# Start-up loads of the router, shared-expert and output-projection weights: issuing queue, order and completion semaphores

A Trainium2 kernel in raw Bass, reviewed for correctness before it was run.

## The reference

~~~python
import numpy as np
import jax
import jax.numpy as jnp
def _softmax(x, axis=-1):
    return jax.nn.softmax(x, axis=axis)
def _gelu(x):
    return jax.nn.gelu(x, approximate=True)
def _silu(x):
    return jax.nn.silu(x)
def _sigmoid(x):
    return jax.nn.sigmoid(x)
def _layernorm(x, axis=-1, eps=1e-05):
    m = jnp.mean(x, axis=axis, keepdims=True)
    v = jnp.var(x, axis=axis, keepdims=True)
    return (x - m) / jnp.sqrt(v + eps)
def _scatter_add(tgt, idx, src, axis=0):
    return tgt.at[idx].add(src)
def _segment_sum(src, seg, n):
    return jax.ops.segment_sum(src, seg, n)
kernel_name = 'mk_seq_postln_d1_jaxref_r8_47a452'
def setup_inputs(seed: int=0):
    np.random.seed(seed)
    _w = jnp.asarray
    def _L0_attn_setup():
        import jax, jax.numpy as jnp
        import numpy as np
        B, L, HID = (2, 512, 256)
        H, D = (16, HID // 16)
        C = 64
        LOWR = 16
        GLN = 16.0
        EPS = 1e-05
        def _gla_forward(x, Wq, Wk, Wv, Wg1, Wg2, bg2, Wgate, norm_w, Wo):
            Bx, Lx, _ = x.shape
            NC = Lx // C
            scale = D ** (-0.5)
            def heads(y):
                return y.reshape(Bx, Lx, H, D).transpose(0, 2, 1, 3)
            q = heads(x @ Wq)
            k = heads(x @ Wk)
            v = heads(x @ Wv)
            gk = heads(jax.nn.log_sigmoid(x @ Wg1 @ Wg2 + bg2) / GLN)
            def chunked(y):
                return y.reshape(Bx, H, NC, C, D).transpose(2, 0, 1, 3, 4)
            qc, kc, vc = (chunked(q), chunked(k), chunked(v))
            Gc = jnp.cumsum(chunked(gk), axis=3)
            tril = jnp.tril(jnp.ones((C, C), bool))
            S0 = jnp.zeros((Bx, H, D, D), jnp.float32)
            def step(S, inp):
                Q, K, V, G = inp
                Gbase = G[:, :, 0]
                qg = Q * scale * jnp.exp(G)
                o_inter = jnp.einsum('bhld,bhdv->bhlv', qg, S)
                Qh = Q * jnp.exp(G - Gbase[:, :, None]) * scale
                Kh = K * jnp.exp(Gbase[:, :, None] - G)
                A = jnp.einsum('bhld,bhsd->bhls', Qh, Kh)
                A = jnp.where(tril, A, 0.0)
                o_intra = jnp.einsum('bhls,bhsv->bhlv', A, V)
                glast = G[:, :, -1]
                Ks = K * jnp.exp(glast[:, :, None] - G)
                S_new = S * jnp.exp(glast)[..., None] + jnp.einsum('bhld,bhlv->bhdv', Ks, V)
                return (S_new, o_inter + o_intra)
            S_final, o_chunks = jax.lax.scan(step, S0, (qc, kc, vc, Gc))
            o = o_chunks.transpose(1, 3, 0, 2, 4).reshape(Bx, Lx, H, D)
            o = o_chunks.transpose(1, 2, 0, 3, 4).reshape(Bx, H, Lx, D).transpose(0, 2, 1, 3)
            o = o * jax.lax.rsqrt(jnp.mean(o * o, axis=-1, keepdims=True) + EPS) * norm_w
            o = o.reshape(Bx, Lx, HID)
            g = x @ Wgate
            o = o * (g * jax.nn.sigmoid(g))
            return (o @ Wo, S_final)
        def _reference_tuple_inner(x, Wq, Wk, Wv, Wg1, Wg2, bg2, Wgate, norm_w, Wo):
            return _gla_forward(x, Wq, Wk, Wv, Wg1, Wg2, bg2, Wgate, norm_w, Wo)
        key = jax.random.key(seed)
        ks = jax.random.split(key, 10)
        s = lambda fan_in: 1.0 / np.sqrt(fan_in)
        return {'x': jax.random.normal(ks[0], (B, L, HID), jnp.float32), 'Wq': jax.random.normal(ks[1], (HID, HID), jnp.float32) * s(HID), 'Wk': jax.random.normal(ks[2], (HID, HID), jnp.float32) * s(HID), 'Wv': jax.random.normal(ks[3], (HID, HID), jnp.float32) * s(HID), 'Wg1': jax.random.normal(ks[4], (HID, LOWR), jnp.float32) * s(HID), 'Wg2': jax.random.normal(ks[5], (LOWR, HID), jnp.float32) * s(LOWR), 'bg2': jax.random.normal(ks[6], (HID,), jnp.float32) * 0.1, 'Wgate': jax.random.normal(ks[7], (HID, HID), jnp.float32) * s(HID), 'norm_w': jnp.ones((D,), jnp.float32), 'Wo': jax.random.normal(ks[8], (HID, HID), jnp.float32) * s(HID)}
    _L0_attn_in = _L0_attn_setup()
    def _L0_ffn_setup():
        import jax, jax.numpy as jnp
        import numpy as np
        E = 64
        K = 6
        CAP = 64
        SCALE = 1.0
        H = 256
        I = 96
        SI = I * 2
        B, S = (2, 128)
        def _moe(x, gate_w, gate_up_proj, down_proj, shared_gate_w, shared_up_w, shared_down_w):
            b, s, h = x.shape
            T = b * s
            xf = x.reshape(T, h)
            scores = jax.nn.softmax(xf @ gate_w.T, axis=-1)
            topk_w, topk_idx = jax.lax.top_k(scores, K)
            topk_w = topk_w * SCALE
            flat_e = topk_idx.reshape(-1)
            order = jnp.argsort(flat_e)
            sorted_e = flat_e[order]
            sorted_tok = (order // K).astype(jnp.int32)
            sorted_w = topk_w.reshape(-1)[order]
            counts = jnp.zeros((E,), jnp.int32).at[flat_e].add(1)
            offsets = jnp.cumsum(counts) - counts
            pos = jnp.arange(T * K, dtype=jnp.int32) - offsets[sorted_e]
            buf_tok = jnp.full((E, CAP), T, jnp.int32).at[sorted_e, pos].set(sorted_tok, mode='drop')
            buf_w = jnp.zeros((E, CAP), x.dtype).at[sorted_e, pos].set(sorted_w, mode='drop')
            xp = jnp.concatenate([xf, jnp.zeros((1, h), x.dtype)], axis=0)
            gx = xp[buf_tok]
            gu = jnp.einsum('ech,ehi->eci', gx, gate_up_proj)
            g, u = jnp.split(gu, 2, axis=-1)
            hid = jax.nn.silu(g) * u
            eo = jnp.einsum('eci,eih->ech', hid, down_proj) * buf_w[..., None]
            routed = jnp.zeros((T + 1, h), x.dtype).at[buf_tok.reshape(-1)].add(eo.reshape(-1, h))[:T]
            shared = jax.nn.silu(xf @ shared_gate_w.T) * (xf @ shared_up_w.T) @ shared_down_w.T
            return (routed + shared).reshape(b, s, h)
        key = jax.random.key(seed)
        ks = jax.random.split(key, 7)
        x = jax.random.normal(ks[0], (B, S, H), jnp.float32)
        gate_w = jax.random.normal(ks[1], (E, H), jnp.float32) * 0.02
        gate_up_proj = jax.random.normal(ks[2], (E, H, 2 * I), jnp.float32) * 0.02
        down_proj = jax.random.normal(ks[3], (E, I, H), jnp.float32) * 0.02
        shared_gate_w = jax.random.normal(ks[4], (SI, H), jnp.float32) * 0.02
        shared_up_w = jax.random.normal(ks[5], (SI, H), jnp.float32) * 0.02
        shared_down_w = jax.random.normal(ks[6], (H, SI), jnp.float32) * 0.02
        return dict(x=x, gate_w=gate_w, gate_up_proj=gate_up_proj, down_proj=down_proj, shared_gate_w=shared_gate_w, shared_up_w=shared_up_w, shared_down_w=shared_down_w)
    _L0_ffn_in = _L0_ffn_setup()
    _d = {'L0_attn_x': _L0_attn_in['x'], 'L0_attn_Wq': _L0_attn_in['Wq'], 'L0_attn_Wk': _L0_attn_in['Wk'], 'L0_attn_Wv': _L0_attn_in['Wv'], 'L0_attn_Wg1': _L0_attn_in['Wg1'], 'L0_attn_Wg2': _L0_attn_in['Wg2'], 'L0_attn_bg2': _L0_attn_in['bg2'], 'L0_attn_Wgate': _L0_attn_in['Wgate'], 'L0_attn_norm_w': _L0_attn_in['norm_w'], 'L0_attn_Wo': _L0_attn_in['Wo'], 'L0_ffn_gate_w': _L0_ffn_in['gate_w'], 'L0_ffn_gate_up_proj': _L0_ffn_in['gate_up_proj'], 'L0_ffn_down_proj': _L0_ffn_in['down_proj'], 'L0_ffn_shared_gate_w': _L0_ffn_in['shared_gate_w'], 'L0_ffn_shared_up_w': _L0_ffn_in['shared_up_w'], 'L0_ffn_shared_down_w': _L0_ffn_in['shared_down_w']}
    _x0 = _d['L0_attn_x']
    _d['L0_attn_x'] = jax.random.normal(jax.random.fold_in(jax.random.key(seed), 1), (2, 512, 256), dtype=_x0.dtype)
    del _x0
    return _d
def reference(L0_attn_x, L0_attn_Wq, L0_attn_Wk, L0_attn_Wv, L0_attn_Wg1, L0_attn_Wg2, L0_attn_bg2, L0_attn_Wgate, L0_attn_norm_w, L0_attn_Wo, L0_ffn_gate_w, L0_ffn_gate_up_proj, L0_ffn_down_proj, L0_ffn_shared_gate_w, L0_ffn_shared_up_w, L0_ffn_shared_down_w):
    def _L0_attn_ref(x, Wq, Wk, Wv, Wg1, Wg2, bg2, Wgate, norm_w, Wo):
        import jax, jax.numpy as jnp
        import numpy as np
        B, L, HID = (2, 512, 256)
        H, D = (16, HID // 16)
        C = 64
        LOWR = 16
        GLN = 16.0
        EPS = 1e-05
        def _gla_forward(x, Wq, Wk, Wv, Wg1, Wg2, bg2, Wgate, norm_w, Wo):
            Bx, Lx, _ = x.shape
            NC = Lx // C
            scale = D ** (-0.5)
            def heads(y):
                return y.reshape(Bx, Lx, H, D).transpose(0, 2, 1, 3)
            q = heads(x @ Wq)
            k = heads(x @ Wk)
            v = heads(x @ Wv)
            gk = heads(jax.nn.log_sigmoid(x @ Wg1 @ Wg2 + bg2) / GLN)
            def chunked(y):
                return y.reshape(Bx, H, NC, C, D).transpose(2, 0, 1, 3, 4)
            qc, kc, vc = (chunked(q), chunked(k), chunked(v))
            Gc = jnp.cumsum(chunked(gk), axis=3)
            tril = jnp.tril(jnp.ones((C, C), bool))
            S0 = jnp.zeros((Bx, H, D, D), jnp.float32)
            def step(S, inp):
                Q, K, V, G = inp
                Gbase = G[:, :, 0]
                qg = Q * scale * jnp.exp(G)
                o_inter = jnp.einsum('bhld,bhdv->bhlv', qg, S)
                Qh = Q * jnp.exp(G - Gbase[:, :, None]) * scale
                Kh = K * jnp.exp(Gbase[:, :, None] - G)
                A = jnp.einsum('bhld,bhsd->bhls', Qh, Kh)
                A = jnp.where(tril, A, 0.0)
                o_intra = jnp.einsum('bhls,bhsv->bhlv', A, V)
                glast = G[:, :, -1]
                Ks = K * jnp.exp(glast[:, :, None] - G)
                S_new = S * jnp.exp(glast)[..., None] + jnp.einsum('bhld,bhlv->bhdv', Ks, V)
                return (S_new, o_inter + o_intra)
            S_final, o_chunks = jax.lax.scan(step, S0, (qc, kc, vc, Gc))
            o = o_chunks.transpose(1, 3, 0, 2, 4).reshape(Bx, Lx, H, D)
            o = o_chunks.transpose(1, 2, 0, 3, 4).reshape(Bx, H, Lx, D).transpose(0, 2, 1, 3)
            o = o * jax.lax.rsqrt(jnp.mean(o * o, axis=-1, keepdims=True) + EPS) * norm_w
            o = o.reshape(Bx, Lx, HID)
            g = x @ Wgate
            o = o * (g * jax.nn.sigmoid(g))
            return (o @ Wo, S_final)
        def _reference_tuple_inner(x, Wq, Wk, Wv, Wg1, Wg2, bg2, Wgate, norm_w, Wo):
            return _gla_forward(x, Wq, Wk, Wv, Wg1, Wg2, bg2, Wgate, norm_w, Wo)
        return _reference_tuple_inner(x, Wq, Wk, Wv, Wg1, Wg2, bg2, Wgate, norm_w, Wo)[0]
    def _L0_ffn_ref(x, gate_w, gate_up_proj, down_proj, shared_gate_w, shared_up_w, shared_down_w):
        import jax, jax.numpy as jnp
        import numpy as np
        E = 64
        K = 6
        CAP = 64
        SCALE = 1.0
        H = 256
        I = 96
        SI = I * 2
        B, S = (2, 128)
        def _moe(x, gate_w, gate_up_proj, down_proj, shared_gate_w, shared_up_w, shared_down_w):
            b, s, h = x.shape
            T = b * s
            xf = x.reshape(T, h)
            scores = jax.nn.softmax(xf @ gate_w.T, axis=-1)
            topk_w, topk_idx = jax.lax.top_k(scores, K)
            topk_w = topk_w * SCALE
            flat_e = topk_idx.reshape(-1)
            order = jnp.argsort(flat_e)
            sorted_e = flat_e[order]
            sorted_tok = (order // K).astype(jnp.int32)
            sorted_w = topk_w.reshape(-1)[order]
            counts = jnp.zeros((E,), jnp.int32).at[flat_e].add(1)
            offsets = jnp.cumsum(counts) - counts
            pos = jnp.arange(T * K, dtype=jnp.int32) - offsets[sorted_e]
            buf_tok = jnp.full((E, CAP), T, jnp.int32).at[sorted_e, pos].set(sorted_tok, mode='drop')
            buf_w = jnp.zeros((E, CAP), x.dtype).at[sorted_e, pos].set(sorted_w, mode='drop')
            xp = jnp.concatenate([xf, jnp.zeros((1, h), x.dtype)], axis=0)
            gx = xp[buf_tok]
            gu = jnp.einsum('ech,ehi->eci', gx, gate_up_proj)
            g, u = jnp.split(gu, 2, axis=-1)
            hid = jax.nn.silu(g) * u
            eo = jnp.einsum('eci,eih->ech', hid, down_proj) * buf_w[..., None]
            routed = jnp.zeros((T + 1, h), x.dtype).at[buf_tok.reshape(-1)].add(eo.reshape(-1, h))[:T]
            shared = jax.nn.silu(xf @ shared_gate_w.T) * (xf @ shared_up_w.T) @ shared_down_w.T
            return (routed + shared).reshape(b, s, h)
        return _moe(x, gate_w, gate_up_proj, down_proj, shared_gate_w, shared_up_w, shared_down_w)
    x = L0_attn_x
    x = _layernorm(x + _L0_attn_ref(x, L0_attn_Wq, L0_attn_Wk, L0_attn_Wv, L0_attn_Wg1, L0_attn_Wg2, L0_attn_bg2, L0_attn_Wgate, L0_attn_norm_w, L0_attn_Wo), axis=-1)
    x = _layernorm(x + _L0_ffn_ref(x, L0_ffn_gate_w, L0_ffn_gate_up_proj, L0_ffn_down_proj, L0_ffn_shared_gate_w, L0_ffn_shared_up_w, L0_ffn_shared_down_w), axis=-1)
    return x
_drawn_inputs = setup_inputs
def setup_inputs(seed=0):
    import zlib
    import numpy as np
    out = dict(_drawn_inputs(seed))
    spreads = {'L0_attn_norm_w': (1.0, 0.2)}
    factors = {'L0_ffn_gate_w': 8.0,
     'L0_ffn_gate_up_proj': 8.0,
     'L0_ffn_down_proj': 8.0,
     'L0_ffn_shared_gate_w': 3.925,
     'L0_ffn_shared_up_w': 3.885,
     'L0_ffn_shared_down_w': 3.876}
    for name, (base, spread) in spreads.items():
        noise = np.random.default_rng([zlib.crc32(name.encode()), seed]).standard_normal(out[name].shape)
        drawn = base * np.exp(spread * noise) if base else spread * noise
        out[name] = jnp.asarray(drawn.astype(out[name].dtype))
    for name, factor in factors.items():
        out[name] = (out[name] * factor).astype(out[name].dtype)
    return out
~~~

## The kernel before

This version passed the check below.

Parts that the change does not touch are left out, as marked.

~~~python
from contextlib import ExitStack
import numpy as np
import concourse.bass as bass
import concourse.mybir as mybir
F32 = mybir.dt.float32
U32 = mybir.dt.uint32
I32 = mybir.dt.int32
ALU = mybir.AluOpType
ACT = mybir.ActivationFunctionType
AX = mybir.AxisListType
P = 128
B, L, HID = 2, 512, 256
T = B * L
NT = T // P
TPB = L // P
KC = HID // P
H, D = 16, 16
C = 64
LOWR = 16
GLN = 16.0
EPS = 1e-5
E, K, CAP = 64, 6, 64
I = 96
SI = 192
SM = SI // I
NP = E // 2
ROW = HID + 3 * K
WCOL, ICOL, DCOL = HID, HID + K, HID + 2 * K
NOWHERE = 8192
RING = 12
GXR = 6
HEAD, TAIL = 4, 6
RING_FIRST, RING_END = HEAD - 2, NP - TAIL + 1
FIRST = RING_FIRST + RING
EXTRA = NP - RING_END
C_ID, C_BLK, C_TRI, C_ONE, C_CAUS, C_SCAN, C_EI, C_D, C_ECOL, C_PAR, C_EPS, C_END = np.cumsum(
# ... lines 37 to 59 left out
def build(nc, consts, x, Wq, Wk, Wv, Wg1, Wg2, bg2, Wgate, norm_w, Wo, gate_w, gup, down, sg_w, su_w, sd_w, out):
    slots = nc.dram_tensor("slot_rows", [E * CAP, ROW], F32, kind="Internal").ap()
    parts = nc.dram_tensor("choice_rows", [T * K, HID], F32, kind="Internal").ap()
    x_rows = x.rearrange("b (t p) h -> (b t) p h", p=P)
    out_rows = out.rearrange("b (t p) h -> (b t) p h", p=P)
    with ExitStack() as ctx:
        def sb(name, shape, dt=F32):
            return ctx.enter_context(nc.sbuf_tensor(name, shape, dt))
        def ps(name, shape):
            return ctx.enter_context(nc.psum_tensor(name, shape, F32))
        def sem(name):
            return ctx.enter_context(nc.semaphore(name))
        def views(region, *shapes):
            at, out = 0, []
            for shape in shapes:
                n, axes = int(np.prod(shape)), "abc"[:len(shape)]
                v = region[:, at:at + n]
                if len(shape) > 1:
                    v = v.rearrange(f"p ({' '.join(axes)}) -> p {' '.join(axes)}", **dict(zip(axes, shape)))
                out.append(v)
                at += n
            return out
        cst = sb("cst", [P, C_END])
        ident, blk, tri, ones = (cst[:, a:a + P] for a in (C_ID, C_BLK, C_TRI, C_ONE))
        caus = cst[:, C_CAUS:C_CAUS + C].bitcast(I32)
        scan_keep = cst[:, C_SCAN:C_SCAN + KC * P]
        eiota = cst[:, C_EI:C_EI + E]
        eps_col = cst[:, C_EPS:C_EPS + 1]
        wgu_r = sb("wgu_r", [P, FIRST + EXTRA, 2 * KC, 2 * I])
        wdn_r = sb("wdn_r", [P, FIRST + EXTRA, 2, HID])
# ... lines 90 to 93 left out
        Vbd, Vz = V2[:2], V2[2:]
        wg, wo = (sb(n, [P, KC, HID]) for n in ("wg", "wo"))
        wg1 = sb("wg1", [P, KC, LOWR])
        wg2 = sb("wg2", [LOWR + 1, HID])
        nw_col = sb("nw_col", [P, 1])
        raw_g = sb("raw_g", [E, HID])
        raw_s = [sb(n, [I, SM, HID]) for n in ("raw_sg", "raw_su")]
        raw_d = sb("raw_d", [P, KC, SI])
        gwT = sb("gwT", [P, KC, E])
        sT = [sb(n, [P, KC, SI]) for n in ("sgT", "suT")]
# ... lines 104 to 116 left out
        EQ = sb("EQ", [P, KC * P])
        EK = sb("EK", [P, KC * P])
# ... lines 119 to 140 left out
        rstd = sb("rstd", [P, 1])
        x1s = [sb(f"x1s{b}", [P, HID]) for b in range(2)]
        x1T = sb("x1T", [P, KC, P])
        x1_all = sb("x1_all", [P, NT, HID])
        rows = [sb(f"rows{b}", [P, ROW]) for b in range(2)]
        idx_f = sb("idx_f", [P, K])
        x1T_all = sb("x1T_all", [P, NT, KC * P])
        lg = sb("lg", [P, E])
        mx8 = sb("mx8", [P, 8])
        ix8 = sb("ix8", [P, 8], U32)
        nmx = sb("nmx", [P, 1])
        e64 = sb("e64", [P, E])
        e8 = sb("e8", [P, 8])
        esum = sb("esum", [P, 1])
        erec = sb("erec", [P, 1])
        oh = sb("oh", [P, K, E])
        sel = sb("sel", [P, E])
        sel_acc = sb("sel_acc", [P, E])
        pm = sb("pm", [P, K, E])
        pos = sb("pos", [P, K])
        over = sb("over", [P, K])
        slot_f = sb("slot_f", [P, K])
        slot_u = [sb(f"slot_u{b}", [P, K], U32) for b in range(2)]
        filler = sb("filler", [P, 2, ROW])
        zeros = sb("zeros", [P, 3 * HID])
        gxT = Sst[:, 0:2, :]
        sg = Sst[:, 2, 0:2 * I].rearrange("p (a n) -> p a n", a=2)
        hid = Sst[:, 3, 0:2 * I].rearrange("p (a n) -> p a n", a=2)
        hidT = Sst[0:I, 4, :].rearrange("p (a t) -> p a t", a=2)
        junk = sb("junk", [P, K])
        wsel = sb("wsel", [P, GXR])
        dsel = sb("dsel", [P, GXR])
        dest = [sb(f"dest{b}", [P, 1], U32) for b in range(GXR)]
        eo = [soft[:, b // 2, b % 2 * HID:(b % 2 + 1) * HID] for b in range(GXR)]
        sh_g = [sb(f"sh_g{b}", [I, SM, P]) for b in range(2)]
        sh_h = [sb(f"sh_h{b}", [I, SM, P]) for b in range(2)]
        base = x1_all
        cin = [wgu_r[:, 2 * m:2 * m + 2, :, :].rearrange("p a b n -> p (a b n)") for m in range(NT)]
        half_sum = [x1T_all[:, b * K // 2:(b + 1) * K // 2, :].rearrange("p a n -> p (a n)") for b in range(2)]
        bnf = sb("bnf", [P, 6])
        mvf = sb("mvf", [P, 2])
        vf_ln = sb("vf_ln", [P, 1])
        rstdf = sb("rstdf", [P, 1])
        res = [Sst[:, m, :] for m in range(NT)]
        tA, tB, QK, VO, PX, X7 = (ps(n, [P, 512]) for n in ("tA", "tB", "QK", "VO", "PX", "X7"))
        SC = ps("SC", [P, 4, 4 * C])
        SCb = SC[:, :, :].rearrange("p (b u) n -> p b (u n)", b=2)
        OG = VO
        XTb, GUb, DNb = (tA, tB), (QK, VO), (PX, X7)
        HTb = (SC[:, 0, :], SC[:, 2, :])
        SHb = (QK, tB)
        SDb = CSb = (SC[:, 0, :], SC[:, 2, :])
        s = {}
        for n in ("ident cst w_low w_val w_gate w_qk raw nw xall fill zero pre prefilled wo_ready low1 "
                  "rawT rawE xTp xT lowp low Vp V zp qk absd expd lnd gk Dc ex ab kh qh kbd khTp Kt sc am fc Pp T0 T1 U "
                  "og sq sigm qbd ms msl rs sgt on of oTp oT Wop y mv vs vl rst x1 x1Tp x1T x1c x1Tc lgp lg mx ix nmx es idx oh "
                  "sel wr cum acc pm pos sf slot xrow rec "
                  "xtp xt gu sig hid hTp hT dn ev wd dsel dest "
                  "sgp sil shh sdp base hsum csp bnf mvf vfl rsf res").split():
            s[n] = sem("s_" + n)
        d_xin = [sem(f"d_xin{b}") for b in range(2)]
        d_scat = [sem(f"d_scat{b}") for b in range(2)]
        d_w = [sem(f"d_w{k}") for k in range(FIRST + EXTRA)]
        d_gx = [sem(f"d_gx{k}") for k in range(GXR)]
        d_put = [sem(f"d_put{k}") for k in range(GXR)]
        d_cin = [sem(f"d_cin{m}") for m in range(NT)]
        d_out = sem("d_out")
        EARLY = range(0, 5)
        LATE = range(5, NT)
        NRAW = 5 * 16
        def half(m, par, per):
            return (m + (1 if par else 2)) * (per // 2)
        def run_tiles(eng, body):
            for i in range(-2, 2):
                body(i, i % 2)
            with eng.Fori(1, NT // 2 - 1) as h:
                body(h * 2, 0)
                body(h * 2 + 1, 1)
            for i in range(NT - 2, NT + 2):
                body(i, i % 2)
        def run_pairs(eng, body):
            for k in range(HEAD):
                body(k, k, 0)
            with eng.Fori(0, (NP + 2 - HEAD - TAIL) // RING) as h:
                for k in range(HEAD, HEAD + RING):
                    body(h * RING + k, k, h)
            for p in range(NP + 2 - TAIL, NP + 2):
                body(p, p, 0)
        def run_shared(eng, body, tiles):
            for m in range(tiles.start, tiles.stop + 1):
                body(m, m < tiles.stop, m > tiles.start)
        def slot_loads(k, h):
            return h * (16 * RING // GXR) + (k // GXR + 1) * 16
        def put_done(k, h):
            return h * (16 * RING // GXR) + (k // GXR + 2) * 16
        def weight_loads(k, h):
            return h * 32 + ((k - RING_FIRST) // RING + 1) * 32 if RING_FIRST <= k < RING_END else 32
        block = ctx.enter_context(nc.Block())
        @block.sync
        def _(sp):
            def load_x(m, par):
                sp.dma_start(x_in[par][:, :], x_rows[m]).then_inc(d_xin[par], 16)
            def load_weight(t, w, n):
                sp.dma_start(t[:, :, :], w.rearrange("(c p) n -> p c n", p=P)).then_inc(s[n], 16)
            sp.dma_start(ident, consts[:, C_ID:C_ID + P]).then_inc(s["ident"], 16)
            load_x(0, 0)
            load_weight(wg1, Wg1, "w_low")
            load_weight(wg, Wgate, "w_gate")
            sp.dma_start(wg2[0:LOWR, :], Wg2).then_inc(s["w_gate"], 16)
            sp.dma_start(wg2[LOWR:LOWR + 1, :], bg2.rearrange("(a n) -> a n", a=1)).then_inc(s["w_gate"], 16)
            sp.dma_start(cst[:, C_ID + P:C_END], consts[:, C_ID + P:C_END]).then_inc(s["cst"], 16)
            load_weight(wq, Wq, "w_qk")
            load_weight(wk, Wk, "w_qk")
            load_weight(wv, Wv, "w_val")
            load_x(1, 1)
            sp.wait_ge(s["xTp"], 1)
            load_x(2, 0)
            sp.dma_start(x_all[:, :, :], x_rows.rearrange("t p h -> p t h")).then_inc(s["xall"], 16)
            for h in range(P // D):
                sp.dma_start(nw_col[h * D:(h + 1) * D, :], norm_w.rearrange("(d a) -> d a", a=1)).then_inc(s["nw"], 16)
            sp.wait_ge(s["xTp"], 2)
            load_x(3, 1)
            sp.wait_ge(s["fill"], 2)
            sp.dma_start(slots.rearrange("(p a) n -> p a n", p=P),
                          filler[:, 0:1, :].to_broadcast([P, E * CAP // P, ROW])).then_inc(s["prefilled"], 16)
            def load_weights(q):
                at = weight_place(q)
                sp.dma_start(wgu_r[:, at, :, :], gup[2 * q:2 * q + 2].rearrange("e (c p) n -> p (e c) n", p=P))\
                    .then_inc(d_w[at], 16)
                sp.dma_start(wdn_r[0:I, at, :, :], down[2 * q:2 * q + 2].rearrange("e p n -> p e n")).then_inc(d_w[at], 16)
            def load_slots(p):
                sp.dma_start(gx[:, p % GXR, :], slots[p * P:(p + 1) * P]).then_inc(d_gx[p % GXR], 16)
            for m in range(4, NT + 3):
                if m < NT:
                    sp.wait_ge(s["xTp"], m - 1)
                    load_x(m, m % 2)
                else:
                    sp.wait_ge(s["y"], m - 5)
                for q in range(2 * m - 8, 2 * m - 6):
                    load_weights(q)
            sp.wait_ge(s["og"], NT)
            for q in range(RING_END, NP):
                load_weights(q)
            for par in range(2):
                sp.wait_ge(d_scat[par], half(NT - 2 + par, par, K * 16))
            for p in range(GXR):
                load_slots(p)
            q = FIRST
            for p in range(GXR, NP):
                sp.wait_ge(s["xtp"], p - GXR + 1)
                sp.wait_ge(s["dsel"], p - GXR + 1)
                load_slots(p)
                if q < RING_END and p >= FIRST - 3 + (q - FIRST) * 3 // 2:
                    sp.wait_ge(s["dn"], q - RING + 1)
                    load_weights(q)
                    q += 1
            for k in range(GXR):
                sp.wait_ge(d_put[k], 16 * (1 + len(range(k, NP, GXR))))
            for m in range(NT):
                sp.dma_start(cin[m], parts[m * P * K:(m + 1) * P * K].rearrange("(p k) h -> p (k h)", k=K))\
                    .then_inc(d_cin[m], 16)
            for m in range(NT):
                sp.wait_ge(s["res"], m + 1)
                sp.dma_start(out_rows[m], res[m]).then_inc(d_out, 16)
            sp.wait_ge(d_out, 16 * NT)
        @block.gpsimd
        def _(pool):
            pool.memset(low[:, :], 1.0).then_inc(s["low1"], 1)
            pool.memset(filler[:, :, :], 0.0).then_inc(s["fill"], 1)
            pool.wait_ge(s["fill"], 1)
            pool.memset(filler[:, :, ICOL:ICOL + K], -1.0).then_inc(s["fill"], 1)
            pool.memset(zeros[:, :], 0.0).then_inc(s["zero"], 1)
            for b in range(2):
                pool.memset(Vbd[b][:, :, :], 0.0).then_inc(s["pre"], 1)
                pool.memset(Vz[b][:, :, :], 0.0).then_inc(s["pre"], 1)
            pool.memset(Qbd[:, :, :, :], 0.0).then_inc(s["pre"], 1)
            pool.memset(Am[:, :, :, :], 0.0).then_inc(s["pre"], 1)
            pool.memset(fb[1][:, :], 1.0).then_inc(s["pre"], 1)
            pool.memset(sel_acc[:, :], 0.0).then_inc(s["pre"], 1)
            for b in range(B):
                pool.memset(Sst[:, b * (TPB + 1), :], 0.0).then_inc(s["pre"], 1)
            def fill_choice_rows():
                pool.wait_ge(s["zero"], 1)
                pool.wait_ge(s["prefilled"], 16)
                for k in range(GXR):
                    a, b = k * T // P // GXR, (k + 1) * T // P // GXR
# ... lines 327 to 368 left out
        def _(pe):
            def mm(o, a, b, start, stop=True):
                return pe.matmul(o, a, b, start=start, stop=stop, skip_group_check=True)
            def t_weights():
                pe.wait_ge(s["raw"], NRAW)
                for c in range(KC):
                    pe.transpose(SCb[:, 0, c * E:(c + 1) * E], raw_g[:, c * P:(c + 1) * P], ident[0:E, 0:E])
                for n, bank in enumerate((SCb[:, 1, :], PX)):
                    for c in range(KC):
                        for m in range(SM):
                            pe.transpose(bank[:, c * SI + m * I:c * SI + (m + 1) * I],
                                         raw_s[n][:, m, c * P:(c + 1) * P], ident[0:I, 0:I])
                for m in range(SM):
                    for c in range(KC):
                        last = pe.transpose(X7[0:I, m * HID + c * P:m * HID + (c + 1) * P],
                                            raw_d[:, c, m * I:(m + 1) * I], ident)
                last.then_inc(s["rawT"], 1)
            def t_x(m, par):
                if first(m):
                    pe.wait_ge(s["ident"], 16)
                pe.wait_ge(d_xin[par], half(m, par, 16))
                if alive(m - 3, NT):
                    pe.wait_ge(s["y"], m - 2)
                for c in range(KC):
                    last = pe.transpose(tA[:, c * P:(c + 1) * P], x_in[par][:, c * P:(c + 1) * P], ident)
                last.then_inc(s["xTp"], 1)
            def t_k(m, par):
                pe.wait_ge(s["kh"], m + 1)
                pe.wait_ge(s["qh"], m + 1)
                for c in range(KC):
                    last = pe.transpose(QK[:, c * P:(c + 1) * P], Kh[:, c, :], ident)
                last.then_inc(s["khTp"], 1)
            def scores(m, par):
# ... lines 402 to 411 left out
            def t_o(m, par):
# ... lines 413 to 415 left out
                for c in range(KC):
                    last = pe.transpose(tA[:, 256 + c * P:256 + (c + 1) * P], of[:, c * P:(c + 1) * P], ident)
                last.then_inc(s["oTp"], 1)
            def low_rank(m, par):
                pe.wait_ge(s["xT"], m + 1)
                if first(m):
                    pe.wait_ge(s["w_low"], 16)
                if alive(m - 1, NT):
                    pe.wait_ge(s["kh"], m)
# ... lines 425 to 428 left out
            def values(m, par):
                if first(m):
                    pe.wait_ge(s["w_val"], 16)
                if alive(m - 2, NT):
                    pe.wait_ge(s["on"], m - 1)
# ... lines 434 to 438 left out
            def output_gate(m, par):
                if alive(m - 1, NT):
                    pe.wait_ge(s["sgt"], m)
                if first(m):
                    pe.wait_ge(s["w_gate"], 3 * 16)
                for c in range(KC):
                    mm(tB[:, HID:2 * HID], xT[:, c, :], wg[:, c, :], c == 0, c == KC - 1)
# ... lines 446 to 450 left out
            def queries_keys(m, par):
                if first(m):
                    pe.wait_ge(s["w_qk"], 2 * 16)
                else:
                    pe.wait_ge(s["Kt"], m)
# ... lines 456 to 461 left out
            def out_proj(m, par):
                pe.wait_ge(s["oT"], m + 1)
                if first(m):
                    pe.wait_ge(s["wo_ready"], 2)
                for c in range(KC):
                    last = mm(tA[:, 0:HID], oT[:, c, :], wo[:, c, :], c == 0, c == KC - 1)
                last.then_inc(s["Wop"], 1)
            def state(m, par):
# ... lines 470 to 479 left out
            def t_x1(m, par):
                pe.wait_ge(s["x1"], m + 1)
                for c in range(KC):
                    last = pe.transpose(X7[:, c * P:(c + 1) * P], x1s[par][:, c * P:(c + 1) * P], ident)
                last.then_inc(s["x1Tp"], 1)
            def count(m, par):
# ... lines 486 to 585 left out
            def pair_step(p, k, h):
                if alive(p, NP):
# ... lines 588 to 592 left out
                    for c in range(KC):
                        last = pe.transpose(XTb[k % 2][:, c * P:(c + 1) * P], gx[:, k % GXR, c * P:(c + 1) * P], ident)
                    last.then_inc(s["xtp"], 1)
                if alive(p - 2, NP):
                    if k == 2:
                        pe.wait_ge(s["base"], EARLY.stop)
                    pe.wait_ge(s["hid"], p - 1)
                    pe.transpose(HTb[k % 2][0:I, 0:P], hid[:, k % 2, :], ident).then_inc(s["hTp"], 1)
                if alive(p - 1, NP):
                    q, r = (k - 1) % 2, weight_place(k - 1)
# ... lines 603 to 622 left out
            for m in range(NT):
# ... lines 624 to 628 left out
                for k in range(K // 2):
                    mm(CSb[m % 2], ident, half_sum[m % 2][:, k * HID:(k + 1) * HID], k == 0, False)
                mm(CSb[m % 2], ident, base[:, m, :], False).then_inc(s["csp"], 1)
        @block.scalar
        def _(act):
# ... lines 634 to 655 left out
            def ev_low(m, par):
                act.wait_ge(s["lowp"], m + 1)
                if first(m):
                    act.wait_ge(s["low1"], 1)
                copy(low[0:LOWR, :], QK[0:LOWR, HID:HID + P]).then_inc(s["low"], 1)
            def ev_v(m, par):
# ... lines 662 to 668 left out
            def soft(m, par):
# ... lines 670 to 676 left out
                if first(m):
                    act.wait_ge(s["cst"], 16)
                act.activation(z_ln[:, :], z_exp[:, :], ACT.Ln, bias=ones[:, 0:1]).then_inc(s["lnd"], 1)
            def ln_std(m, par):
                act.wait_ge(s["mv"], m + 1)
                act.activation(dev2[:, :], y[:, :], ACT.Square, bias=nmean[:, :], accum_out=vsum[:, :]).then_inc(s["vs"], 1)
                act.wait_ge(s["vs"], m + 1)
                act.activation(v_ln[:, :], vsum[:, :], ACT.Ln, bias=eps_col, scale=1.0 / HID).then_inc(s["vl"], 1)
                act.wait_ge(s["vl"], m + 1)
                act.activation(rstd[:, :], v_ln[:, :], ACT.Exp, scale=-0.5).then_inc(s["rst"], 1)
            def decays(m, par):
                act.wait_ge(s["gk"], m + 1)
                if first(m):
                    act.wait_ge(s["pre"], 10)
                act.activation(sigm[:, :], lsg[:, HID:2 * HID], ACT.Exp).then_inc(s["sigm"], 1)
                act.wait_ge(s["Dc"], m + 1)
                d = Dc[:, :, :].rearrange("p u s -> p (u s)")
                act.activation(EQ[:, :], d, ACT.Exp, scale=1.0 / GLN)
                act.activation(EK[:, :], d, ACT.Exp, scale=-1.0 / GLN).then_inc(s["ex"], 1)
                if alive(m - 1, NT):
                    act.wait_ge(s["fc"], 2 * m)
                act.activation(fa[par][:, :], gk[:, :, 0], ACT.Exp, scale=1.0 / GLN)
                act.activation(fb[par][:, :], Dc[:, :, C - 1], ACT.Exp, scale=1.0 / GLN).then_inc(s["ab"], 1)
            def ev_x1(m, par):
                act.wait_ge(s["x1Tp"], m + 1)
                if alive(m - 1, NT):
                    act.wait_ge(s["x1Tc"], m)
                copy(x1T[:, :, :].rearrange("p c t -> p (c t)"), X7[:, 0:256]).then_inc(s["x1T"], 1)
            def keep_x1(m, par):
                act.wait_ge(s["x1"], m + 1)
                act.nop(nofuse=True)
                copy(x1_all[:, bass.ds(m, 1), :].rearrange("p a h -> p (a h)"), x1s[par][:, :]).then_inc(s["x1c"], 1)
            def keep_x1T(m, par):
                act.wait_ge(s["x1T"], m + 1)
                act.nop(nofuse=True)
                copy(x1T_all[:, bass.ds(m, 1), :].rearrange("p a h -> p (a h)"),
                     x1T[:, :, :].rearrange("p c t -> p (c t)")).then_inc(s["x1Tc"], 1)
            def fill_rows(m, par):
                act.wait_ge(s["x1c"], m + 1)
                if alive(m - 2, NT):
                    act.wait_ge(d_scat[par], half(m - 2, par, K * 16))
                act.nop(nofuse=True)
                copy(rows[par][:, 0:HID], x1_all[:, bass.ds(m, 1), :].rearrange("p a h -> p (a h)")).then_inc(s["xrow"], 1)
            def ev_logits(m, par):
                act.wait_ge(s["lgp"], m + 1)
                copy(lg[:, :], X7[:, HID:HID + E]).then_inc(s["lg"], 1)
            def spread_q(m, par):
                act.wait_ge(s["qh"], m + 1)
                for j in range(4):
                    r = slice(32 * j, 32 * j + 32)
                    last = copy(Qbd[r, :, j, :], Qh[par][r, :, :].rearrange("p g (c t) -> p (g c) t", c=2))
                last.then_inc(s["qbd"], 1)
            def softmax(m, par):
                act.wait_ge(s["nmx"], m + 1)
                act.activation(e64[:, :], lg[:, :], ACT.Exp, bias=nmx[:, :], accum_out=esum[:, :])
                act.activation(e8[:, :], mx8[:, :], ACT.Exp, bias=nmx[:, :]).then_inc(s["es"], 1)
            act.wait_ge(s["ident"], 16)
            act.dma_start(raw_g[:, :], gate_w).then_inc(s["raw"], 16)
            for t, w in zip(raw_s, (sg_w, su_w)):
                act.dma_start(t[:, :, :], w.rearrange("(m p) n -> p m n", p=I)).then_inc(s["raw"], 16)
            act.dma_start(raw_d[:, :, :], sd_w.rearrange("(c p) n -> p c n", p=P)).then_inc(s["raw"], 16)
            act.dma_start(wo[:, :, :], Wo.rearrange("(c p) n -> p c n", p=P)).then_inc(s["raw"], 16)
            def tile_step(i, par):
                now, nxt, prev = alive(i, NT), alive(i + 1, NT), alive(i - 1, NT)
                if prev:
                    ev_o(i - 1, 1 - par)
                if alive(i - 2, NT):
                    ev_logits(i - 2, par)
                start = isinstance(i, int) and i == -1
                if nxt:
                    soft(i + 1, 1 - par)
                    if not start:
                        ev_v(i + 1, 1 - par)
                    decays(i + 1, 1 - par)
                last, end = isinstance(i, int) and i == NT - 1, isinstance(i, int) and i >= NT
                if end:
                    softmax(i - 2, par)
                if prev:
                    ln_std(i - 1, 1 - par)
                if alive(i + 2, NT):
                    ev_x(i + 2, par)
                if last:
                    gate_in(i, par)
                if alive(i - 2, NT) and not end:
                    softmax(i - 2, par)
                if last:
                    ev_x1(i - 1, 1 - par)
                if nxt:
                    spread_q(i + 1, 1 - par)
                if now and not last:
                    gate_in(i, par)
                if alive(i + 2, NT):
                    ev_low(i + 2, par)
                if now:
                    rms(i, par)
                if alive(i - 2, NT):
                    fill_rows(i - 2, par)
                if prev:
                    keep_x1(i - 1, 1 - par)
                    if not last:
                        ev_x1(i - 1, 1 - par)
                if nxt:
                    ev_k(i + 1, 1 - par)
                if start:
                    ev_v(i + 1, 1 - par)
                if prev:
                    keep_x1T(i - 1, 1 - par)
            run_tiles(act, tile_step)
            def shared_step(m, gate_up, down_prev):
                if gate_up:
                    par = m % 2
                    act.wait_ge(s["sgp"], m + 1)
                    if m >= 2:
                        act.wait_ge(s["shh"], m - 1)
                    g = SHb[par][0:I, :].rearrange("p (a n t) -> p a n t", a=SM, n=2)
                    act.activation(sh_g[par][:, :, :], g[:, :, 0, :], ACT.Silu).then_inc(s["sil"], 1)
            run_shared(act, shared_step, EARLY)
            def pair_step(p, k, h):
                if alive(p, NP):
                    act.wait_ge(s["xtp"], p + 1)
                    if alive(p - 2, NP):
                        act.wait_ge(s["gu"], p - 1)
                    copy(gxT[:, k % 2, :], XTb[k % 2][:, 0:HID]).then_inc(s["xt"], 1)
                if alive(p - 1, NP):
                    q = (k - 1) % 2
                    act.wait_ge(s["gu"], p)
                    if alive(p - 3, NP):
                        act.wait_ge(s["hid"], p - 2)
                    act.activation(sg[:, q, :], GUb[q][:, 0:I], ACT.Silu).then_inc(s["sig"], 1)
                if alive(p - 2, NP):
                    q, r = k % 2, (k - 2) % GXR
                    act.wait_ge(s["dn"], p - 1)
                    act.wait_ge(s["wd"], p - 1)
                    act.wait_ge(d_put[r], put_done(k - 2 - GXR, h))
                    act.activation(eo[r][:, :], DNb[q][:, 0:HID], ACT.Copy, scale=wsel[:, r:r + 1]).then_inc(s["ev"], 1)
            run_pairs(act, pair_step)
            run_shared(act, shared_step, LATE)
            act.preload_act_table_set("natural_log_exp_and_others")
            def final_std(m):
                act.wait_ge(s["mvf"], m + 1)
                act.activation(vf_ln[:, :], mvf[:, 1:2], ACT.Ln, bias=eps_col).then_inc(s["vfl"], 1)
                act.wait_ge(s["vfl"], m + 1)
                act.activation(rstdf[:, :], vf_ln[:, :], ACT.Exp, scale=-0.5).then_inc(s["rsf"], 1)
            with act.Fori(0, NT) as m:
                final_std(m)
        @block.vector
        def _(dve):
            dve.wait_ge(s["cst"], 16)
            dve.wait_ge(s["pre"], 10)
            def keep_weights():
                dve.wait_ge(s["rawT"], 1)
                dve.tensor_copy(gwT[:, :, :].rearrange("p c e -> p (c e)"), SCb[:, 0, 0:KC * E]).then_inc(s["rawE"], 1)
                for n, bank in enumerate((SCb[:, 1, :], PX)):
                    dve.tensor_copy(sT[n][:, :, :].rearrange("p c i -> p (c i)"), bank[:, 0:KC * SI]).then_inc(s["rawE"], 1)
                dve.tensor_copy(sdT[:, :, :].rearrange("p m h -> p (m h)"), X7[0:I, :]).then_inc(s["rawE"], 1)
            def scale_wo():
                dve.wait_ge(s["raw"], NRAW)
                dve.wait_ge(s["nw"], 16 * (P // D))
                for c in range(KC):
                    dve.tensor_scalar(wo[:, c, :], wo[:, c, :], nw_col[:, 0:1], None, ALU.mult).then_inc(s["wo_ready"], 1)
            def squares(m, par):
                dve.wait_ge(s["sq"], m + 1)
                dve.tensor_reduce(ms[:, :], sq[:, :].rearrange("p (h d) -> p h d", d=D), AX.X, ALU.add).then_inc(s["ms"], 1)
            def gated(m, par):
                dve.wait_ge(s["rs"], m + 1)
                dve.tensor_tensor(on[:, :].rearrange("p (h d) -> p h d", d=D),
                                  OG[:, 0:HID].rearrange("p (h d) -> p h d", d=D),
                                  rs[:, :].unsqueeze(2).to_broadcast([P, H, D]), ALU.mult).then_inc(s["on"], 1)
                dve.wait_ge(s["on"], m + 1)
                dve.tensor_tensor(of[:, :], on[:, :], sgate[par][:, :], ALU.mult).then_inc(s["of"], 1)
            def causal(m, par):
                dve.wait_ge(s["sc"], m + 1)
                dve.nop(nofuse=True)
                dve.copy_predicated(Am[:, :, :, :], caus.unsqueeze(1).unsqueeze(1).to_broadcast([P, 4, 4, C]),
                                    SC[:, :, :].rearrange("p u (j t) -> p u j t", t=C)).then_inc(s["am"], 1)
            def post_sum(m, par):
                if first(m):
                    dve.wait_ge(s["xall"], 16)
                dve.wait_ge(s["Wop"], m + 1)
                dve.scalar_tensor_tensor(y[:, :], tA[:, 0:HID], 1.0, x_all[:, bass.ds(m, 1), :].rearrange("p a h -> p (a h)"),
                                         ALU.mult, ALU.add, accum_out=ysum[:, :]).then_inc(s["y"], 1)
            def post_mean(m, par):
                dve.wait_ge(s["y"], m + 1)
                dve.tensor_scalar(nmean[:, :], ysum[:, :], -1.0 / HID, None, ALU.mult).then_inc(s["mv"], 1)
            def post_norm(m, par):
                dve.wait_ge(s["rst"], m + 1)
                if alive(m - 2, NT):
                    dve.wait_ge(s["x1c"], m - 1)
                dve.tensor_scalar(x1s[par][:, :], y[:, :], nmean[:, :], rstd[:, :], ALU.add, ALU.mult)\
                    .then_inc(s["x1"], 1)
            def queried_state(m, par, c):
                slot = m + m // TPB
                src = Umid[:, :, :] if c else Sst[:, bass.ds(slot, 1), :].rearrange("p a (g n) -> p (a g) n", g=KC)
                if c:
                    dve.wait_ge(s["U"], 2 * m + 1)
                else:
                    dve.wait_ge(s["fc"], 2 * m + 2)
                    if alive(m - 1, NT):
                        dve.wait_ge(s["U"], 2 * m)
                        dve.wait_ge(s["og"], m)
                for g in range(KC):
                    last = dve.scalar_tensor_tensor(Tst[c][:, g, :], src[:, g, :], fc[par][:, c, g:g + 1], blk,
                                                    ALU.mult, ALU.mult)
                last.then_inc(s[f"T{c}"], 1)
            def closing_state(m, par, c):
                slot = m + m // TPB + 1
                dst = Sst[:, bass.ds(slot, 1), :].rearrange("p a (g n) -> p (a g) n", g=KC) if c else Umid[:, :, :]
                dve.wait_ge(s[f"T{c}"], m + 1)
                dve.wait_ge(s["Pp"], m + 1)
                dve.tensor_tensor(dst, PX[:, :].rearrange("p (g c n) -> p g c n", g=KC, c=2)[:, :, c, :],
# ... lines 887 to 897 left out
            def decayed(m, par):
# ... lines 899 to 905 left out
                for h in range(2):
                    last = dve.tensor_scalar(Kbd[:, :, h, :], Kh[:, :, :].rearrange("p g (c t) -> p (g c) t", c=2),
                                             cst[:, C_PAR + h:C_PAR + h + 1], None, ALU.mult)
                last.then_inc(s["kbd"], 1)
            def top8(m, par):
# ... lines 911 to 927 left out
            def place(m, par):
# ... lines 929 to 938 left out
                dve.tensor_copy(rows[par][:, ICOL:ICOL + K], idx_f[:, :])
                dve.tensor_copy(rows[par][:, DCOL:DCOL + K], cst[:, bass.ds(C_D + m * K, K)]).then_inc(s["wr"], 1)
                dve.wait_ge(s["pm"], m + 1)
                dve.tensor_reduce(pos[:, :], pm[:, :, :], AX.X, ALU.add).then_inc(s["pos"], 1)
# ... lines 943 to 1018 left out
            def pair_step(p, k, h):
                if alive(p, NP):
                    r = k % GXR
                    dve.wait_ge(d_gx[r], slot_loads(k, h))
                    dve.wait_ge(d_put[r], put_done(k - GXR, h))
                    ecol = cst[:, bass.ds(C_ECOL + p, 1)]
                    dve.scalar_tensor_tensor(junk[:, :], gx[:, r, ICOL:ICOL + K], ecol, gx[:, r, WCOL:WCOL + K],
                                             ALU.is_equal, ALU.mult, accum_out=wsel[:, r:r + 1]).then_inc(s["wd"], 1)
# ... lines 1027 to 1064 left out
_INS = ["L0_attn_x", "L0_attn_Wq", "L0_attn_Wk", "L0_attn_Wv", "L0_attn_Wg1", "L0_attn_Wg2", "L0_attn_bg2",
        "L0_attn_Wgate", "L0_attn_norm_w", "L0_attn_Wo", "L0_ffn_gate_w", "L0_ffn_gate_up_proj", "L0_ffn_down_proj",
        "L0_ffn_shared_gate_w", "L0_ffn_shared_up_w", "L0_ffn_shared_down_w"]
def kernel(**inputs):
# ... lines 1069 to 1072 left out
    args = [nc.dram_tensor("consts", arrays["consts"].shape, F32, kind="ExternalInput").ap()]
    for name in _INS:
        a = np.ascontiguousarray(inputs[name])
        arrays[f"in_{name}"] = a
        args.append(nc.dram_tensor(f"in_{name}", a.shape, mybir.dt.from_np(a.dtype), kind="ExternalInput").ap())
    args.append(nc.dram_tensor("result", (B, L, HID), F32, kind="ExternalOutput").ap())
# ... lines 1079 to 1082 left out
~~~

## The change

The change takes the five start-up weight loads off the Activation engine's instruction stream and issues them all from the sync engine, so that Activation begins its tile loop without a wait and five DMA issues in front of it. The router and shared-expert weights go out after `wq` and `wk`, and `wo` goes out after the second tile of `x`. `wo` gets its own semaphore `w_out`, so the wait in `scale_wo` no longer counts the router and shared-expert weights. `NRAW` falls to the four loads that remain on `raw`.

~~~diff
--- before.py
+++ after.py
@@ -190,9 +190,9 @@
         HTb = (SC[:, 0, :], SC[:, 2, :])
         SHb = (QK, tB)
         SDb = CSb = (SC[:, 0, :], SC[:, 2, :])
         s = {}
-        for n in ("ident cst w_low w_val w_gate w_qk raw nw xall fill zero pre prefilled wo_ready low1 "
+        for n in ("ident cst w_low w_val w_gate w_qk w_out raw nw xall fill zero pre prefilled wo_ready low1 "
                   "rawT rawE xTp xT lowp low Vp V zp qk absd expd lnd gk Dc ex ab kh qh kbd khTp Kt sc am fc Pp T0 T1 U "
                   "og sq sigm qbd ms msl rs sgt on of oTp oT Wop y mv vs vl rst x1 x1Tp x1T x1c x1Tc lgp lg mx ix nmx es idx oh "
                   "sel wr cum acc pm pos sf slot xrow rec "
                   "xtp xt gu sig hid hTp hT dn ev wd dsel dest "
@@ -206,9 +206,9 @@
         d_cin = [sem(f"d_cin{m}") for m in range(NT)]
         d_out = sem("d_out")
         EARLY = range(0, 5)
         LATE = range(5, NT)
-        NRAW = 5 * 16
+        NRAW = 4 * 16
         def half(m, par, per):
             return (m + (1 if par else 2)) * (per // 2)
         def run_tiles(eng, body):
             for i in range(-2, 2):
@@ -250,10 +250,15 @@
             sp.dma_start(wg2[LOWR:LOWR + 1, :], bg2.rearrange("(a n) -> a n", a=1)).then_inc(s["w_gate"], 16)
             sp.dma_start(cst[:, C_ID + P:C_END], consts[:, C_ID + P:C_END]).then_inc(s["cst"], 16)
             load_weight(wq, Wq, "w_qk")
             load_weight(wk, Wk, "w_qk")
+            sp.dma_start(raw_g[:, :], gate_w).then_inc(s["raw"], 16)
+            for t, w in zip(raw_s, (sg_w, su_w)):
+                sp.dma_start(t[:, :, :], w.rearrange("(m p) n -> p m n", p=I)).then_inc(s["raw"], 16)
+            sp.dma_start(raw_d[:, :, :], sd_w.rearrange("(c p) n -> p c n", p=P)).then_inc(s["raw"], 16)
             load_weight(wv, Wv, "w_val")
             load_x(1, 1)
+            load_weight(wo, Wo, "w_out")
             sp.wait_ge(s["xTp"], 1)
             load_x(2, 0)
             sp.dma_start(x_all[:, :, :], x_rows.rearrange("t p h -> p t h")).then_inc(s["xall"], 16)
             for h in range(P // D):
@@ -729,14 +734,8 @@
             def softmax(m, par):
                 act.wait_ge(s["nmx"], m + 1)
                 act.activation(e64[:, :], lg[:, :], ACT.Exp, bias=nmx[:, :], accum_out=esum[:, :])
                 act.activation(e8[:, :], mx8[:, :], ACT.Exp, bias=nmx[:, :]).then_inc(s["es"], 1)
-            act.wait_ge(s["ident"], 16)
-            act.dma_start(raw_g[:, :], gate_w).then_inc(s["raw"], 16)
-            for t, w in zip(raw_s, (sg_w, su_w)):
-                act.dma_start(t[:, :, :], w.rearrange("(m p) n -> p m n", p=I)).then_inc(s["raw"], 16)
-            act.dma_start(raw_d[:, :, :], sd_w.rearrange("(c p) n -> p c n", p=P)).then_inc(s["raw"], 16)
-            act.dma_start(wo[:, :, :], Wo.rearrange("(c p) n -> p c n", p=P)).then_inc(s["raw"], 16)
             def tile_step(i, par):
                 now, nxt, prev = alive(i, NT), alive(i + 1, NT), alive(i - 1, NT)
                 if prev:
                     ev_o(i - 1, 1 - par)
@@ -829,9 +828,9 @@
                 for n, bank in enumerate((SCb[:, 1, :], PX)):
                     dve.tensor_copy(sT[n][:, :, :].rearrange("p c i -> p (c i)"), bank[:, 0:KC * SI]).then_inc(s["rawE"], 1)
                 dve.tensor_copy(sdT[:, :, :].rearrange("p m h -> p (m h)"), X7[0:I, :]).then_inc(s["rawE"], 1)
             def scale_wo():
-                dve.wait_ge(s["raw"], NRAW)
+                dve.wait_ge(s["w_out"], 16)
                 dve.wait_ge(s["nw"], 16 * (P // D))
                 for c in range(KC):
                     dve.tensor_scalar(wo[:, c, :], wo[:, c, :], nw_col[:, 0:1], None, ALU.mult).then_inc(s["wo_ready"], 1)
             def squares(m, par):
~~~

## The check

The check is the build for the chip, then a run in the instruction-level simulator with its race detector on. The run must end, and the outputs must be finite and agree with the reference within bounds. The ways it can end:

A. it passes
B. a data race: two accesses to the same memory (SBUF, PSUM or DRAM) that nothing orders, a PSUM bank conflict among them
C. a semaphore race: a wait that different increments can meet, or an increment or clear that is not ordered with a wait and can change what the wait sees
D. deadlock or hang: instructions wait on each other for ever, whether the build finds the cycle, the simulator stops, or the run times out
E. NaN or inf turns up in an output or on the way
F. wrong values: finite, but they differ from the reference by more than the check allows
G. a read of memory that was never written or still holds another tile's data, or an access out of bounds
H. the build refuses the kernel: no space, an operand or instruction that the hardware rules do not allow, or a check of the builder such as low-precision accumulation
I. the chip stops the program with an error

## The review, before the run

**Count on `raw`.** The new sync code issues `raw_g` once, the `raw_s` loop twice and `raw_d` once, each with `.then_inc(s["raw"], 16)`. That totals 64. `NRAW = 4 * 16` is also 64, so `pe.wait_ge(s["raw"], NRAW)` in `t_weights` is met only when all four have landed. The Trainium skill's DMA page says only the full count proves that data has landed, and the wait asks for the full count. No subset of the increments reaches 64. The old ACT loads are removed, so nothing is issued twice.

**Count on `w_out`.** One load, `load_weight(wo, Wo, "w_out")`, adds 16, and `dve.wait_ge(s["w_out"], 16)` waits for 16. The name is in the semaphore list, so `s["w_out"]` resolves.

**`wo` itself.** The DMA writes it, DVE scales it in place after `w_out` and `nw`, and PE reads it in `out_proj` after `pe.wait_ge(s["wo_ready"], 2)`. `scale_wo` increments `wo_ready` once for each of KC = 2 chunks. The chain is complete. The rearrange in `load_weight` is the one the removed ACT line used, so the layout is unchanged.

**`raw_g`, `raw_s`, `raw_d`.** Each is a separate `sb(...)` allocation. The DMA writes them and PE reads them in `t_weights`. DVE reads only the transposed copies in PSUM, after `dve.wait_ge(s["rawT"], 1)`. DVE losing its own wait on `raw` therefore exposes no visible access.

**The removed `act.wait_ge(s["ident"], 16)`.** This deserves the closest look, since it may have ordered something by accident.
- No visible ACT operand is `ident`.
- ACT does read `ones` and `eps_col`. They arrive with the second constants load, and `soft` takes `act.wait_ge(s["cst"], 16)` before its first use of `ones`. `eps_col` comes later in the same stream.
- - ACT's visible early work in `tile_step` depends on PE results, as `ev_low` does through `lowp`.
- PE waits for `ident` itself in `t_x` at the first tile, before any transpose, so PE never relied on ACT.

**Deadlock.** All five moved loads stand before sync's first wait, `sp.wait_ge(s["xTp"], 1)`. That wait needs only `ident` and `x_in[0]`, both issued earlier. `raw` and `w_out` thus depend on no compute. The `nw` loads still follow that same wait, as before. ACT loses a wait and gains none.

**Order and time.** About 655 kB now precedes `wv` on the sync queue: 64 kB plus three loads of 192 KiB. `values` waits on `w_val`, so this costs time only. The same skill page says issuing engines share the same 16 DMA engines, so moving queues changes no capacity rule. `x_in[1]` is still covered: `half(1, 1, 16)` is 16, which is one load on `d_xin[1]`.

**Resources.** The named list holds 110 semaphores and the `d_` groups add 44, giving 154. The skill's overview gives 256 per core. SBUF and PSUM allocations are unchanged.

**Python scope.** The loop variables `t` and `w` become locals of the sync function. `load_weight` has its own parameters of those names, and no other visible sync helper uses them.

**Numerics and shapes.** The bytes, destinations and arithmetic are the same. The moved loads are plain fp32 copies, which the sync queue accepts.

**Least trust.** The omitted lines could hold another user of `raw`, or a view over a raw buffer that leaned on DVE's old wait. The visible aliases, for example on `Sst`, `wgu_r`, `x1T_all` and `soft`, are not on a raw buffer. `wo` has no visible reader besides `scale_wo` and `out_proj`.

Chances: A 95%, B 1.5%, C 0.7%, D 1%, E 0.3%, F 0.5%, G 0.5%, H 0.4%, I 0.1%.

Forecast: A

## The result

The version passed the check.

## Which parts matter

Each of these was run through the same check:

- the change without its part at lines 254 to 256 (from `load_weight(wv, Wv, "w_val")`) of the kernel before: deadlocked ("DeadlockException: Deadlock detected! / simulate(): machine quiescent with 57 timeline(s) still parked — deadlock: /   core 0 I-1680: parked on SemWait { wait: SyncWait { sync_type: semaphore, id: 118, ant_name: Some("s_xTp"), wait_mode: sem_ge_imm, wait_value: Some(2), wait_reg: None }, receive_overhead_ns: 8 }")
- the change without its part at lines 733 to 738 (from `act.wait_ge(s["ident"], 16)`) of the kernel before: failed with a data race ("RaceCondition: Single-core race (core 0) / WRITE(raw_g) without proper synchronization with prior op WRITE(raw_g) that updates s_raw to 16, but this WRITE only waited on s_raw >= 0. Both are SDMA packets (numbered per (queue, engine) ring, over the whole run, in the order their producers registered them): prior is packets on HWDGE queue of Activation (qActDynamicHW) engines 0,1,2,3,4,5,6,7,8,9,10,11,12,13,14,15 (#0 on engine 0); current is packets on HWDGE queue of SP (qSPDynamicHW) engines 0,1,2,3,4,5,6,7,8,9,10,11,12,13,14,15 (#9 on engine 0): differen")
- the change without its part at lines 833 to 833 (from `dve.wait_ge(s["raw"], NRAW)`) of the kernel before: passed the check

## Why

**Loads on `raw`.** After the change sync issues `raw_g` once, `raw_s` twice and `raw_d` once, each adding 16. That is 64, which equals `NRAW = 4 * 16`. `pe.wait_ge(s["raw"], NRAW)` in `t_weights` therefore passes only when all four have landed. Had `NRAW` stayed at `5 * 16`, that wait would ask for 80 and get 64 (not run).

**One writer for each raw buffer.** The ACT loads have to go when the sync loads come. With the ACT block kept, the check failed with "WRITE(raw_g) without proper synchronization with prior op WRITE(raw_g)", one write on the Activation queue and one on the SP queue. With the ACT block gone, `raw_g` has a single DMA writer.

**The loads must exist somewhere.** With the sync part left out, nothing raised `raw` or `w_out`, and the run deadlocked with a timeline parked on `s_xTp` at 2. In code order:
- Sync issues `load_x(1, 1)`, passes `sp.wait_ge(s["xTp"], 1)`, issues `load_x(2, 0)`, `x_all` and the `nw` loads, and then stands at `sp.wait_ge(s["xTp"], 2)`.
- The increment it needs is the second `last.then_inc(s["xTp"], 1)` in `t_x` on PE. For that tile `t_x` waits only for `d_xin[1]`, whose load was already issued.
- So PE was most likely held earlier, and `pe.wait_ge(s["raw"], NRAW)` in `t_weights` is a wait that could never be met in that run.

The call of `t_weights` is in lines left out, and ACT may hold a wait on the same value. The printed message does not settle which engine's wait it names.

In the full change, all five loads stand before sync's first wait, `sp.wait_ge(s["xTp"], 1)`. As far as the printed `t_x` shows, that wait needs the `ident` and `x_in[0]` loads, both issued earlier. No moved load depends on compute.

**`wo`.** The DMA writes it, `scale_wo` reads and rewrites it, and `out_proj` reads it after `pe.wait_ge(s["wo_ready"], 2)`. The direct order for the first step is `dve.wait_ge(s["w_out"], 16)` against the single load on `w_out`.

The third run kept the old line, `dve.wait_ge(s["raw"], NRAW)`, and still passed. `raw` says nothing about `wo` any more, so something else ordered the load before DVE in that run. The visible candidate is the next line, `dve.wait_ge(s["nw"], 16 * (P // D))`. The eight `nw` loads are issued on the same sync queue after `wo`. The Trainium skill's "DMA: Bandwidth & Descriptors" says a semaphore increment lands only after every earlier write of its SDMA engine. By that page's rule, a 16-row copy and a 128-partition copy each use 16 engines. The full 128 on `nw` would then imply that `wo` had landed. This is an inference, and omitted DVE lines could also matter.

The `w_out` wait is thus not what this check turned on. It is the order that holds whatever the place or shape of the `nw` loads.

**ACT's lost `ident` wait.** The full change dropped it and passed, so no conflict the detector reports depended on it.

## On a chip

A simulator pass does not show whether start-up gets faster on a chip. The skill's DMA page says that issuing engines share the same 16 DMA engines and that spreading issue saves only sequencer time; nothing shown measures the later arrival of `wv` behind about 655 kB.

## The review in hindsight

The forecast was right. The deciding steps were the count of 64 against `NRAW`, the remark that the ACT loads are removed "so nothing is issued twice", and the placing of all five loads before sync's first wait. The first two left-out runs bear on the count and on the removed loads: a race on `raw_g` when the loads are doubled, and a deadlock when they are missing. No run tested the placing.

The review called the `wo` chain complete through `w_out`, which is correct. It did not notice that the `nw` wait on the next line probably gives the same order, as the third run suggests. That does not affect the forecast.

## What to carry to other kernels

When loads move from one engine's queue to another, check three things together: the old issue is gone, the new issue exists, and the total on each semaphore equals the number in the wait that is meant to cover all its loads. Keeping both issues gave a race here, and keeping neither gave a deadlock. Check also that the moved loads stand before any wait in the new stream that depends on their consumers. A version that passes with a direct wait removed may be resting on a later DMA's semaphore, so give each buffer a wait on its own load.
